# A change to a kernel

A Trainium2 kernel in raw Bass. Each change is traced through the code before it is run; then its result is given, and at the end why.

## The inputs

From the reference program:

~~~python
kernel_name = 'mk_adj_preln_d4_adj_r2_84b14e'
~~~

The reference program's inputs, by name, type and shape:

~~~text
x: float32 [8, 1024, 128]
adj: float32 [1024, 1024]
L0_gnn_Wg0: float32 [128, 128]
L0_gnn_bg0: float32 [128]
L0_gnn_Wg1: float32 [128, 128]
L0_gnn_bg1: float32 [128]
L0_gnn_Wih: float32 [4, 512, 128]
L0_gnn_Whh: float32 [4, 512, 128]
L0_gnn_bih: float32 [4, 512]
L0_gnn_bhh: float32 [4, 512]
L1_gnn_W1: float32 [128, 128]
L1_gnn_b1: float32 [128]
L1_gnn_W2: float32 [128, 128]
L1_gnn_b2: float32 [128]
L2_gnn_W1: float32 [128, 256]
L2_gnn_W2: float32 [256, 512]
L2_gnn_W3: float32 [512, 128]
L3_gnn_W: float32 [128, 128]
L3_gnn_a: float32 [256, 1]
~~~

## The kernel

This version passes the check below. Parts that the changes do not touch are left out, as marked.

~~~python
from contextlib import ExitStack
import concourse.bass as bass
import numpy as np
from concourse import mybir
P = 128
B = 8
N = 1024
C = N // P
F = 128
HALF = 512
SKIPS = 4
TINY = 1e-20
NOTHING = 1e-30
# ... lines 14 to 23 left out
class Stage:
# ... lines 25 to 32 left out
    def sb(self, name, *shape):
        return self.ctx.enter_context(self.nc.sbuf_tensor(f"{self.name}_{name}", list(shape), F32))
    def ps(self, name, *shape):
        return self.ctx.enter_context(self.nc.psum_tensor(f"{self.name}_{name}", list(shape), F32))
    def sem(self, name):
        self.sems.append(self.nc.alloc_semaphore(f"{self.name}_{name}"))
        return self.sems[-1]
    def block(self):
        return self.ctx.enter_context(self.nc.Block())
def in_order(eng, sem, base=0):
    count = [0]
    def step(ins, wait=True):
        count[0] += 1
        ins.then_inc(sem, 1)
        if wait:
            eng.wait_ge(sem, base + count[0])
        return count[0]
    return step
# ... lines 51 to 54 left out
def transpose_adjacency(nc, adj, ident_d, adjT_d):
    with Stage(nc, "at") as st:
        a = st.sb("a", P, C, N)
        t = st.sb("t", P, C, N)
        ident = st.sb("ident", P, P)
        ps = st.ps("ps", P, 2, HALF)
        loaded, turned, copied, stored = (st.sem(x) for x in ("loaded", "turned", "copied", "stored"))
# ... lines 62 to 86 left out
def laplacian(nc, adj, adjT_d, ident_d, L_d, alone_d):
    with Stage(nc, "lp") as st:
# ... lines 89 to 92 left out
        ident, other = st.sb("ident", P, P), st.sb("other", P, P)
        rs, cs, dg, deg, guard, dinv, has = (st.sb(x, P, C) for x in ("rs", "cs", "dg", "deg", "guard", "dinv", "has"))
        ps = st.ps("ps", P, 2, HALF)
        loaded, chain, inverse, spread, stored = (st.sem(x) for x in ("loaded", "chain", "inverse", "spread", "stored"))
        guarded, rooted, root = st.sem("guarded"), st.sem("rooted"), st.sb("root", P, C)
        block = st.block()
        @block.scalar
        def _(act):
            act.wait_ge(guarded, 1)
            nc.scalar.activation(root[:], guard[:], ACT.Sqrt).then_inc(rooted, 1)
# ... lines 103 to 121 left out
        def _(dve):
            step = in_order(dve, chain)
            dve.wait_ge(loaded, 48)
            step(nc.vector.reduce_sum(rs[:], a[:], AX), wait=False)
# ... lines 126 to 129 left out
            step(nc.vector.tensor_tensor(deg[:], rs[:], cs[:], ALU.add))
            step(nc.vector.tensor_tensor(deg[:], deg[:], dg[:], ALU.subtract))
            step(nc.vector.tensor_scalar(has[:], deg[:], 0.0, None, ALU.is_gt))
            nc.vector.tensor_scalar(guard[:], deg[:], NOTHING, None, ALU.max).then_inc(guarded, 1)
            dve.wait_ge(rooted, 1)
            step(nc.vector.reciprocal(rs[:], root[:]))
            step(nc.vector.tensor_tensor(rs[:], rs[:], guard[:], ALU.mult))
            step(nc.vector.tensor_tensor(rs[:], rs[:], root[:], ALU.add))
            step(nc.vector.tensor_scalar(rs[:], rs[:], 0.5, None, ALU.mult))
            step(nc.vector.reciprocal(guard[:], rs[:]))
# ... lines 140 to 144 left out
                step(nc.vector.scalar_tensor_tensor(out=blk, in0=ident[:], scalar=deg[:, c:c + 1], in1=blk,
                                                    op0=ALU.mult, op1=ALU.add))
            dve.wait_ge(spread, 1)
            step(nc.vector.tensor_copy(drow[:], ps[:].rearrange("p a b -> p (a b)")))
            for c in range(C):
                last = nc.vector.scalar_tensor_tensor(out=a[:, c, :], in0=a[:, c, :], scalar=dinv[:, c:c + 1],
                                                      in1=drow[:], op0=ALU.mult, op1=ALU.mult)
                step(last)
            nc.vector.memset(tmp[:, 0:1], 0.0).then_inc(inverse, 1)
            step(nc.vector.tensor_tensor(t[:], a[:], a[:], ALU.mult))
            step(nc.vector.tensor_scalar(other[:], ident[:], -1.0, 1.0, ALU.mult, ALU.add))
            for c in range(C):
                step(nc.vector.tensor_tensor(t[:, c, c * P:(c + 1) * P], t[:, c, c * P:(c + 1) * P], other[:], ALU.mult))
# ... lines 158 to 163 stand in the diff
        V = st.sb("V", P, C, N)
        R, Rs = st.sb("R", P, N), st.sb("Rs", P, N)
        ident, nswap = st.sb("ident", P, P), st.sb("nswap", P, P)
# ... lines 167 to 191 stand in the diff
            for g in range(PANELS):
                with eng.Fori(0, PANEL - (g == PANELS - 1)) as i:
                    body(g // 2, i, i + (g % 2) * PANEL)
                if g < PANELS - 1:
                    end(g)
        def pieces(s):
            return [(x, min(x + HALF, N)) for x in range(s, N, HALF)]
        @block.sync
        def _(sp):
# ... lines 201 to 207 stand in the diff
            sp.dma_start(DE_d[1:2, :], E[0:1, :]).then_inc(stored, 16)
            sp.dma_start(DE_d[2:3, :], TAU[0:1, :]).then_inc(stored, 16)
            sp.wait_ge(stored, 64)
        @block.scalar
        def _(act):
            act.wait_ge(loaded, 48)
            act.wait_ge(dcol, 1)
            act.sem_inc(row_ready, 1)
            def weights(j, col):
                act.wait_ge(row_ready, j + 1)
                nc.scalar.copy(pick[:], col.to_broadcast([P, P])).then_inc(picked, 1)
                act.wait_ge(cx_ps, j + 1)
                nc.scalar.copy(cf[:, 0:1], ps_c[:, 0:1]).then_inc(cx_ready, 1)
            def body(b, i, jj):
                j = jj + b * P
                weights(j, ident[:, bass.ds(jj, 1)])
                nc.scalar.copy(hot[:, 0:1], ident[:, bass.ds(i, 1)])
# ... lines 225 to 234 stand in the diff
                nc.scalar.copy(Rs[:, s:N], ps_x[:, 0:N - s]).then_inc(swap_kept, 1)
            panels(act, body, end)
            weights(N - 1, ident[:, P - 1:P])
        @block.tensor
        def _(pe):
            def fetch(b, j):
                s = b * P
                pe.wait_ge(picked, j + 1)
                for lo, hi in pieces(s):
                    nc.tensor.matmul(ps_x[:, lo - s:hi - s], pick[:], A[:, b, lo:hi], start=True, stop=False)
                pe.wait_ge(r_done, j + 1)
                nc.tensor.matmul(ps_c[:, 0:1], nswap[:], R[:, bass.ds(j, 1)], start=True, stop=True).then_inc(cx_ps, 1)
                pe.wait_ge(cx_ready, j + 1)
                for lo, hi in pieces(s):
                    last = nc.tensor.matmul(ps_x[:, lo - s:hi - s], cf[:, 0:1].to_broadcast([P, P]), R[:, lo:hi], start=False, stop=True)
                last.then_inc(row_ready, 1)
            def body(b, i, jj):
# ... lines 252 to 269 stand in the diff
                s = g // 2 * P
                pe.wait_ge(r_done, (g + 1) * PANEL + 1)
                for lo, hi in pieces(s):
                    last = nc.tensor.matmul(ps_x[:, lo - s:hi - s], nswap[:], R[:, lo:hi], start=True, stop=True)
                last.then_inc(swapped, 1)
                pe.wait_ge(swap_kept, g + 1)
                for k, c in enumerate(range((g + 1) // 2, C)):
                    ps = ps_p if k % 2 else ps_x
                    if k >= 2:
                        pe.wait_ge(updated, updates[g] + k - 1)
                    for lo, hi in pieces(s):
                        last = nc.tensor.matmul(ps[:, lo - s:hi - s], Rs[:, c * P:(c + 1) * P], R[:, lo:hi], start=True, stop=True)
                    last.then_inc(update_ps, 1)
                pe.wait_ge(cleared, g + 1)
            pe.wait_ge(loaded, 48)
            panels(pe, body, end)
            fetch(C - 1, N - 1)
# ... lines 287 to 294 stand in the diff
            nc.vector.tensor_scalar(nswap[:, PANEL:P], ident[:, 0:PANEL], -1.0, None, ALU.mult)
            nc.vector.memset(R[:], 0.0).then_inc(r_done, 1)
            def body(b, i, jj):
                j = jj + b * P
                s = b * P
                W = N - s
                base = j * CHAIN
                count = [0]
                made = [0]
                def link(ins):
                    count[0] += 1
                    ins.then_inc(chain, 1)
                    return count[0]
                def need(n):
                    dve.wait_ge(chain, base + n)
                def products(n):
                    for _ in range(n):
                        k = made[0]
                        if k == C - b:
# ... lines 314 to 381 stand in the diff
                s = g // 2 * P
                for k, c in enumerate(range((g + 1) // 2, C)):
                    ps = ps_p if k % 2 else ps_x
                    dve.wait_ge(update_ps, updates[g] + k + 1)
                    nc.vector.tensor_tensor(A[:, c, s:N], A[:, c, s:N], ps[:, 0:N - s], ALU.add).then_inc(updated, 1)
                nc.vector.memset(R[:], 0.0).then_inc(cleared, 1)
# ... lines 388 to 394 stand in the diff
SUBS = SEG_ROWS // SUB
def eigenvalues(nc, DE_d, index_d, lam_d):
    with Stage(nc, "ev") as st:
        ROWS = SUB + 2
        D, E, E2, sq = (st.sb(x, P, N) for x in ("D", "E", "E2", "sq"))
        U = st.sb("U", P, SEGMENTS, SUBS * ROWS, 2 * C)
        DL = st.sb("DL", P, SEGMENTS, SEG_ROWS, C)
        M = st.sb("M", P, SEGMENTS * SUBS, ROWS, C)
        last2 = st.sb("last2", P, SEGMENTS, 2, 2 * C)
        t1, t2 = st.sb("t1", P, SEGMENTS, 2 * C), st.sb("t2", P, SEGMENTS, 2 * C)
        size = st.sb("size", P, SEGMENTS, 2 * C * 2)
        top = st.sb("top", P, SEGMENTS, C)
        mix = st.sb("mix", P, SEGMENTS, 2, C)
        m1 = st.sb("m1", P, 2, 2, C)
        idx, lo, mid, nmid, cnt, mtop = (st.sb(x, P, C) for x in ("idx", "lo", "mid", "nmid", "cnt", "mtop"))
        width, bound = st.sb("width", P, 1), st.sb("bound", P, 1)
        loaded, chain, asked, shifted, minors, signs, products, found, stored = (
            st.sem(x) for x in ("loaded", "chain", "asked", "shifted", "minors", "signs", "products", "found", "stored"))
# ... lines 413 to 416 left out
        def _(sp):
            for t, src in ((D, DE_d[0:1, :]), (E, DE_d[1:2, :])):
# ... lines 419 to 421 left out
            sp.dma_start(lam_d, lo[:]).then_inc(stored, 16)
            sp.wait_ge(stored, 16)
        @block.scalar
        def _(act):
            act.wait_ge(loaded, 48)
            with act.Fori(0, BITS) as it:
                act.wait_ge(asked, it + 1)
                for g in range(C):
                    last = nc.scalar.activation(DL[:, :, :, g], D[:].rearrange("p (s r) -> p s r", s=SEGMENTS), ACT.Identity, bias=nmid[:, g:g + 1])
# ... lines 431 to 434 left out
        def _(pool):
            with pool.Fori(0, BITS) as it:
                pool.wait_ge(signs, it + 1)
                nc.gpsimd.tensor_tensor(pairs, after_, before_, ALU.mult).then_inc(products, 1)
        @block.vector
        def _(dve):
            dve.wait_ge(loaded, 48)
            step = in_order(dve, chain)
            step(nc.vector.scalar_tensor_tensor(out=sq[:], in0=D[:], scalar=-1.0, in1=D[:], op0=ALU.mult, op1=ALU.max))
            step(nc.vector.scalar_tensor_tensor(out=E2[:], in0=E[:], scalar=-1.0, in1=E[:], op0=ALU.mult, op1=ALU.max))
# ... lines 445 to 447 left out
            step(nc.vector.tensor_scalar(bound[:], bound[:], 1.00001, NOTHING, ALU.mult, ALU.add))
            step(nc.vector.tensor_scalar(width[:], bound[:], 2.0, None, ALU.mult))
            step(nc.vector.memset(lo[:], 0.0))
            step(nc.vector.tensor_scalar(lo[:], lo[:], bound[:], None, ALU.subtract))
            step(nc.vector.memset(E2[:, 0:1], 0.0))
            step(nc.vector.scalar_tensor_tensor(out=E2[:, 1:N], in0=E[:, 0:N - 1], scalar=-1.0, in1=E[:, 0:N - 1],
# ... lines 454 to 460 left out
            with dve.Fori(0, BITS) as it:
                step = in_order(dve, chain, base=it * per_pass + last_setup)
                step(nc.vector.tensor_scalar(width[:], width[:], 0.5, None, ALU.mult))
                step(nc.vector.tensor_scalar(mid[:], lo[:], width[:], None, ALU.add))
# ... lines 465 to 469 left out
                for b in range(SUBS):
                    for r in range(SUB):
                        i, row = b * SUB + r, b * ROWS + r + 2
                        step(nc.vector.tensor_tensor(t2[:], U[:, :, row - 2, :], e2[:, :, i:i + 1].to_broadcast([P, SEGMENTS, 2 * C]), ALU.mult), wait=False)
                        step(nc.vector.tensor_tensor(k2(t1[:]), k2(U[:, :, row - 1, :]), DL[:, :, i:i + 1, :].to_broadcast(two), ALU.mult))
                        step(nc.vector.tensor_tensor(U[:, :, row, :], t1[:], t2[:], ALU.add))
# ... lines 476 to 481 left out
                    step(nc.vector.tensor_scalar(top[:], top[:], NOTHING, None, ALU.add))
                    step(nc.vector.reciprocal(top[:], top[:]))
                    step(nc.vector.tensor_tensor(flat(to), flat(rows), top[:].rearrange("p s (o g) -> p s o g", o=1).to_broadcast([P, SEGMENTS, 4, C]), ALU.mult))
                for s in range(SEGMENTS - 1):
# ... lines 486 to 489 left out
                    step(nc.vector.scalar_tensor_tensor(out=mtop[:], in0=m1[:, 0, 0], scalar=NOTHING, in1=m1[:, 0, 1], op0=ALU.add, op1=ALU.max))
                    step(nc.vector.reciprocal(mtop[:], mtop[:]))
# ... lines 492 to 495 left out
                dve.wait_ge(products, it + 1)
# ... lines 497 to 499 left out
                step(nc.vector.scalar_tensor_tensor(out=lo[:], in0=cnt[:], scalar=width[:], in1=lo[:], op0=ALU.mult, op1=ALU.add))
            nc.vector.scalar_tensor_tensor(out=lo[:], in0=width[:].to_broadcast([P, C]), scalar=0.5, in1=lo[:],
                                           op0=ALU.mult, op1=ALU.add).then_inc(found, 1)
STRETCHES = N // LEAF
TORN = LEVELS + 1
RECORD = 2 * LEAF + 3 * TORN
def pivots(nc, DE_d, lam_d, torn_d, F_d, B_d):
    with Stage(nc, "pv") as st:
        K = TORN * C
        D, E, E2, aE = st.sb("D", P, N), st.sb("E", P, N), st.sb("E2", P, N + 1), st.sb("aE", P, STRETCHES + 1)
# ... lines 510 to 518 left out
        loaded, chain, free = st.sem("loaded"), st.sem("chain"), st.sem("free")
        run = [st.sem(f"run{x}") for x in "fb"]
        full = [st.sem(f"full{x}") for x in "fb"]
        stored = [[st.sem(f"stored{x}{i}") for i in range(2)] for x in "fb"]
# ... lines 523 to 525 left out
        def _(sp):
            sp.dma_start(D[:], DE_d[0:1, :].to_broadcast([P, N])).then_inc(loaded, 16)
            sp.dma_start(E[:], DE_d[1:2, :].to_broadcast([P, N])).then_inc(loaded, 16)
            sp.dma_start(lam[:], lam_d).then_inc(loaded, 16)
            sp.dma_start(torn[:], torn_d.to_broadcast([P, STRETCHES + 1, TORN])).then_inc(loaded, 16)
            for t in range(STRETCHES):
# ... lines 532 to 537 left out
                sp.sem_inc(free, 1)
        @block.vector
        def _(dve):
            dve.sem_inc(free, 2)
            for x in range(2):
                dve.sem_inc(run[x], 1)
# ... lines 544 to 573 left out
            with dve.Fori(0, STRETCHES // 2) as pair:
                for half in range(2):
                    base = [pair * (2 * LINKS) + (half * LINKS + 1)] * 2
                    count = [0, 0]
                    def link(x, make):
                        dve.wait_ge(run[x], base[x] + count[x])
                        make().then_inc(run[x], 1)
                        count[x] += 1
# ... lines 582 to 611 left out
def eigenvectors(nc, DE_d, lam_d, tear_d, pf_d, pb_d, X_d, sign_d):
    with Stage(nc, "vc") as st:
# ... lines 614 to 617 left out
        D, nE, nEs, E2, Eb, Sg, mask, tmp = (st.sb(x, P, N) for x in ("D", "nE", "nEs", "E2", "Eb", "Sg", "mask", "tmp"))
        torn, ones = st.sb("torn", P, N), st.sb("ones", P, N)
        lam, nlam, rf, rb, uf, ub, gmin, nrm, nrmi, root, zE, tt, res, flag, sgn, thr = (
# ... lines 621 to 623 left out
        loaded, chain, pivots_in, masks, used, norms, roots, xready, xstored, done, stored = (
            st.sem(x) for x in ("loaded", "chain", "pivots", "masks", "used", "norms", "roots", "xready", "xstored", "done", "stored"))
        block = st.block()
        @block.sync
        def _(sp):
            sp.dma_start(D[:], DE_d[0:1, :].to_broadcast([P, N])).then_inc(loaded, 16)
# ... lines 630 to 651 left out
        def _(act):
            act.wait_ge(norms, 1)
            nc.scalar.activation(root[:], nrm[:], ACT.Sqrt).then_inc(roots, 1)
        @block.vector
        def _(dve):
# ... lines 657 to 659 left out
            def vectors(step):
                wide = lambda t: t[:].rearrange("p (i o) -> p i o", o=1).to_broadcast([P, N, C])
                step(nc.vector.reciprocal(Fq[:], Fq[:]), wait=False)
# ... lines 663 to 704 left out
            nc.vector.tensor_scalar(nrm[:], nrm[:], NOTHING, None, ALU.max).then_inc(norms, 1)
# ... lines 706 to 751 left out
def layer_norm(nc, dve, step, x, h, sq, stat, var_ready, root_ready, turn):
    mean, var, root = stat[:, 0, :], stat[:, 1, :], stat[:, 2, :]
# ... lines 754 to 760 left out
    dve.wait_ge(root_ready, turn)
# ... lines 762 to 767 left out
def graph_convolutions(nc, x_d, adjT_d, ident_d, Wg0, bg0, Wg1, bg1, hT_d):
    with Stage(nc, "gc") as st:
        adjT = st.sb("adjT", P, C, N)
        ident = st.sb("ident", P, P)
# ... lines 772 to 778 left out
        consts, loaded, chain, var_ready, root_ready, normed, turned, hT_ready, y_ps, y_ready, z_ps, z_ready, stored = (
            st.sem(n) for n in ("consts", "loaded", "chain", "var", "root", "normed", "turned", "hT", "yps", "y", "zps", "z", "stored"))
        sent = st.sem("sent")
# ... lines 782 to 793 left out
        def _(pool):
            pool.sem_inc(sent, 1)
            for b in range(B):
# ... lines 797 to 799 left out
                pool.sem_inc(sent, 1)
        @block.tensor
        def _(pe):
            pe.sem_inc(turned, 1)
# ... lines 804 to 828 left out
        def _(act):
            act.sem_inc(z_ready, 1)
            with act.Fori(0, B) as b:
                act.wait_ge(var_ready, b + 1)
                nc.scalar.activation(stat[:, 2, :], stat[:, 1, :], ACT.Sqrt).then_inc(root_ready, 1)
# ... lines 834 to 839 left out
        def _(dve):
            dve.sem_inc(y_ready, 1)
# ... lines 842 to 857 left out
def lstms(nc, hT_d, x_d, ident_d, Wih, Whh, bih, bhh, out_d):
    with Stage(nc, "ls") as st:
# ... lines 860 to 862 left out
        ident = st.sb("ident", P, P)
        bi, bh, bias = (st.sb(n, P, SKIPS * 4) for n in ("bi", "bh", "bias"))
        gates = st.sb("gates", P, 4, HALF)
        cell, hid, prod, tc = (st.sb(n, P, HALF) for n in ("cell", "hid", "prod", "tc"))
# ... lines 867 to 869 left out
        loaded, w_ps, w_ready, b_ready, g_ps, g_ready, cells, tanhs, hids, xin, back, summed, stored, zeroed = (
            st.sem(n) for n in ("loaded", "wps", "w", "bias", "gps", "gates", "cells", "tanhs", "hids", "xin", "back", "summed", "stored", "zeroed"))
        chain = st.sem("chain")
# ... lines 873 to 932 left out
        def _(act):
            act.sem_inc(g_ready, 1)
# ... lines 935 to 949 left out
        def _(dve):
            dve.sem_inc(hids, 1)
# ... lines 952 to 957 left out
            for p in range(1, SKIPS + 1):
                n, units, _ = plans[p - 1]
                with dve.Fori(0, units) as u:
                    for k in range(p):
# ... lines 962 to 965 left out
                        else:
                            nc.vector.tensor_tensor(prod[:, 0:n], gates[:, 0, 0:n], gates[:, 2, 0:n], ALU.mult).then_inc(chain, 1)
                            nc.vector.tensor_tensor(cell[:, 0:n], gates[:, 1, 0:n], cell[:, 0:n], ALU.mult).then_inc(chain, 1)
                            dve.wait_ge(chain, u * (2 * (p - 1)) + (sum(plans[q][1] * 2 * q for q in range(p - 1)) + 2 * k))
                            nc.vector.tensor_tensor(cell[:, 0:n], cell[:, 0:n], prod[:, 0:n], ALU.add).then_inc(cells, 1)
# ... lines 971 to 977 left out
def reflector_blocks(nc, V_d, DE_d, ident_d, upper_d, VT_d, W_d):
    with Stage(nc, "rb") as st:
        V = st.sb("V", P, C, N)
        VT = st.sb("VT", P, 2, N)
        ident, upper = st.sb("ident", P, P), st.sb("upper", P, P)
        tau, ntau = st.sb("tau", P, C), st.sb("ntau", P, C)
        A, AT, A2, A2T, TT, W = (st.sb(n, P, C, P) for n in ("A", "AT", "A2", "A2T", "TT", "W"))
        ps = [st.ps(f"ps{i}", P, C, P) for i in range(3)]
        loaded, chain, made, taken, turned, copied, stored = (
            st.sem(n) for n in ("loaded", "chain", "made", "taken", "turned", "copied", "stored"))
        vstored = [st.sem(f"vstored{i}") for i in range(2)]
# ... lines 989 to 993 left out
        def _(sp):
            sp.dma_start(V[:], V_d).then_inc(loaded, 16)
            sp.dma_start(ident[:], ident_d).then_inc(loaded, 16)
            sp.dma_start(upper[:], upper_d).then_inc(loaded, 16)
            with nc.allow_non_contiguous_dma(reason="tau as columns"):
                sp.dma_start(tau[:], DE_d[2:3, :].rearrange("o (c p) -> p (o c)", p=P)).then_inc(loaded, 16)
# ... lines 1000 to 1003 left out
            sp.dma_start(W_d[0], W[:]).then_inc(stored, 16)
# ... lines 1005 to 1009 left out
        def _(pe):
# ... lines 1011 to 1015 left out
            last.then_inc(made, 1)
# ... lines 1017 to 1019 left out
            last.then_inc(made, 1)
            pe.wait_ge(taken, 2)
            for r in range(ROUNDS):
# ... lines 1023 to 1028 left out
                last.then_inc(made, 1)
                for k in range(C):
                    last = nc.tensor.matmul(ps[1][:, k, :], a[:, k, :], at[:, k, :], start=True, stop=True)
                last.then_inc(made, 1)
# ... lines 1033 to 1035 left out
                last.then_inc(made, 1)
# ... lines 1037 to 1039 left out
            last.then_inc(made, 1)
# ... lines 1041 to 1049 left out
        def _(dve):
# ... lines 1051 to 1053 left out
            dve.wait_ge(made, 1)
            step(nc.vector.tensor_tensor(A[:], ps[0][:], bc(upper), ALU.mult))
            nc.vector.tensor_tensor(A[:], A[:], col(ntau), ALU.mult).then_inc(taken, 1)
            dve.wait_ge(made, 2)
# ... lines 1058 to 1060 left out
            for r in range(ROUNDS):
                b, bt = (A2, A2T) if r % 2 == 0 else (A, AT)
                dve.wait_ge(made, 3 * r + 4)
                nc.vector.tensor_copy(b[:], ps[0][:]).then_inc(taken, 1)
                nc.vector.tensor_copy(bt[:], ps[1][:]).then_inc(taken, 1)
                dve.wait_ge(made, 3 * r + 5)
                if r < ROUNDS - 1:
                    nc.vector.tensor_tensor(TT[:], TT[:], ps[2][:], ALU.add).then_inc(taken, 1)
                else:
                    step(nc.vector.tensor_tensor(TT[:], TT[:], ps[2][:], ALU.add))
                    nc.vector.tensor_tensor(TT[:], TT[:], col(tau), ALU.mult).then_inc(taken, 1)
            dve.wait_ge(made, 3 + 3 * ROUNDS)
            nc.vector.tensor_copy(W[:], ps[0][:]).then_inc(taken, 1)
# ... lines 1074 to 1079 left out
def apply_reflectors(nc, name, forward, V_d, VT_d, W_d, src_d, x_d, alone_d, out_d):
    with Stage(nc, name) as st:
        V, VT, G = (st.sb(n, P, C, N) for n in ("V", "VT", "G"))
        W = st.sb("W", P, C, P)
# ... lines 1084 to 1088 left out
        loaded, xin, chain, var_ready, root_ready, normed, w1_ps, w1_ready, w2_ps, w2_ready, prod, applied, summed, stored = (
            st.sem(n) for n in ("loaded", "xin", "chain", "var", "root", "normed", "w1ps", "w1", "w2ps", "w2", "prod", "applied", "summed", "stored"))
        block = st.block()
        order = list(range(C)) if forward else list(reversed(range(C)))
        before = [sum(C - q for q in order[:i]) for i in range(C + 1)]
# ... lines 1094 to 1096 left out
        def _(sp):
            sp.dma_start(V[:], V_d).then_inc(loaded, 16)
            sp.dma_start(VT[:], VT_d.rearrange("k p n -> p k n")).then_inc(loaded, 16)
            sp.dma_start(W[:], W_d[0 if forward else 1]).then_inc(loaded, 16)
# ... lines 1101 to 1116 left out
        if forward:
            @block.scalar
            def _(act):
                with act.Fori(0, B) as b:
                    act.wait_ge(var_ready, b + 1)
                    nc.scalar.activation(stat[:, 2, :], stat[:, 1, :], ACT.Sqrt).then_inc(root_ready, 1)
        @block.tensor
        def _(pe):
# ... lines 1125 to 1127 left out
            for i, k in enumerate(order):
# ... lines 1129 to 1139 left out
                for c in range(k, C):
# ... lines 1141 to 1146 left out
                    last.then_inc(prod, 1)
        @block.vector
        def _(dve):
            if forward:
                dve.sem_inc(normed, 1)
                with dve.Fori(0, B) as b:
# ... lines 1153 to 1156 left out
                    nc.vector.tensor_scalar(G[:, :, bass.ds(b * F, F)], h[:], 0.0, None, ALU.max).then_inc(normed, 1)
                dve.wait_ge(normed, B + 1)
            dve.wait_ge(loaded, 16 * n_loads)
            for i, k in enumerate(order):
# ... lines 1161 to 1164 left out
                for c in range(k, C):
                    n = before[i] + c - k
                    dve.wait_ge(prod, n + 1)
                    nc.vector.tensor_tensor(G[:, c, :], G[:, c, :], flat(ps[2 + n % 2]), ALU.subtract).then_inc(applied, 1)
            if not forward:
# ... lines 1170 to 1174 left out
                with dve.Fori(0, B) as b:
                    dve.wait_ge(xin, b * 16 + 16)
                    nc.vector.tensor_tensor(x[:], x[:], G[:, :, bass.ds(b * F, F)], ALU.add).then_inc(summed, 1)
def lone_nodes(nc, x_d, alone_d, ident_d, W1, b1, W2, b2, out_d):
    with Stage(nc, "ln") as st:
        ident, w1, w2 = (st.sb(n, P, P) for n in ("ident", "w1", "w2"))
# ... lines 1181 to 1185 left out
        consts, xin, chain, var_ready, root_ready, normed, turned, hT_ready, z_ps, z_ready, o_ps, summed, stored = (
            st.sem(n) for n in ("consts", "xin", "chain", "var", "root", "normed", "turned", "hT", "zps", "z", "ops", "summed", "stored"))
# ... lines 1188 to 1221 left out
        def _(act):
            act.wait_ge(consts, 96)
            with act.Fori(0, B) as b:
                act.wait_ge(var_ready, b + 1)
                nc.scalar.activation(stat[:, 2, :], stat[:, 1, :], ACT.Sqrt).then_inc(root_ready, 1)
# ... lines 1227 to 1243 left out
def spectral_layers(nc, X_d, sign_d, F_d, ident_d, W1, b1, W2, b2, out_d):
    with Stage(nc, "sl") as st:
        X, S, G, O = (st.sb(n, P, C, N) for n in ("X", "S", "G", "O"))
        sign = st.sb("sign", P, C)
        ident, w1, w2 = (st.sb(n, P, P) for n in ("ident", "w1", "w2"))
# ... lines 1249 to 1251 left out
        loaded, signed, turned, copied, a_ps, a_ready, h_ps, h_ready, o_ps, o_ready, r_ps, r_ready, stored = (
            st.sem(n) for n in ("loaded", "signed", "turned", "copied", "aps", "a", "hps", "h", "ops", "o", "rps", "r", "stored"))
# ... lines 1254 to 1328 left out
def squared_adjacency_layers(nc, x_d, adjT_d, W1, W2, W3, out_d):
    H1, H2 = 2, 4
    with Stage(nc, "sq") as st:
# ... lines 1332 to 1338 left out
        consts, xin, chain, squared, var_ready, root_ready, normed, made, uT_ready, z1_ready, u2_ready, z2_ready, y3_ready, summed, stored = (
            st.sem(n) for n in ("consts", "xin", "chain", "squared", "var", "root", "normed", "made", "uT", "z1", "u2", "z2", "y3", "summed", "stored"))
# ... lines 1341 to 1356 left out
        def _(pe):
            pe.wait_ge(consts, 64)
            pe.wait_ge(squared, 1)
            with pe.Fori(0, B) as b:
# ... lines 1361 to 1364 left out
                last.then_inc(made, 1)
                pe.wait_ge(uT_ready, b + 1)
                pe.wait_ge(summed, b + 1)
                for g in range(2):
# ... lines 1369 to 1371 left out
                    last.then_inc(made, 1)
                pe.wait_ge(z1_ready, b * 2 + 2)
                for i in range(H1):
# ... lines 1375 to 1378 left out
                    last.then_inc(made, 1)
                pe.wait_ge(u2_ready, b * H1 + H1)
                for q in range(H2):
# ... lines 1382 to 1385 left out
                    last.then_inc(made, 1)
# ... lines 1387 to 1391 left out
                last.then_inc(made, 1)
# ... lines 1393 to 1397 left out
                last.then_inc(made, 1)
# ... lines 1399 to 1429 left out
def graph_attention(nc, x_d, adj, ident_d, W, a, out_d):
    with Stage(nc, "ga") as st:
        NM, E, PT = (st.sb(n, P, C, N) for n in ("NM", "E", "PT"))
        ident, w = st.sb("ident", P, P), st.sb("w", P, F)
# ... lines 1434 to 1540 left out
def program(nc, t, out):
# ... lines 1542 to 1545 left out
    V, DE, lam, X, sign = scratch("V", P, C, N), scratch("DE", 3, N), scratch("lam", P, C), scratch("X", P, C, N), scratch("sign", P, C)
    VT, W, G, G2 = scratch("VT", C, P, N), scratch("W", 2, P, C, P), scratch("G", P, C, N), scratch("G2", P, C, N)
# ... lines 1548 to 1597 left out
~~~

## The check

Each version is built for the chip and then run in the instruction-level simulator with its race detector on. The run must end, and the outputs must be finite and agree with the reference within bounds. A version can fail by a data race, a semaphore race, a deadlock, NaN or inf, wrong values, a read of memory that it has not written, or a refusal by the build. The simulator fills memory that was never written with NaN and refuses most reads of bytes that still belong to an earlier tile.

## Change 1, to the kernel above

~~~diff
--- before.py
+++ after.py
@@ -158,6 +158,7 @@
             step(nc.vector.reduce_sum(cs[:], t[:], AX))
             nc.vector.tensor_scalar(cs[:], cs[:], 0.0, None, ALU.is_equal).then_inc(inverse, 1)
 PANEL = 64
+FACTS = 6
 def tridiagonalise(nc, L_d, ident_d, step_d, V_d, DE_d):
     with Stage(nc, "tr") as st:
         A = st.sb("A", P, C, N)
@@ -167,25 +168,28 @@
         after = st.sb("after", P, 2 * N)
         pick = st.sb("pick", P, P)
         hot = st.sb("hot", P, 2)
-        row, v, D, E, TAU = (st.sb(x, P, N) for x in ("row", "v", "D", "E", "TAU"))
+        v = st.sb("v", P, N)
+        fact, facts = st.sb("fact", P, FACTS), st.sb("facts", P, N, FACTS)
+        D, E, TAU, RS, T1, T2 = (st.sb(x, P, N) for x in ("D", "E", "TAU", "RS", "T1", "T2"))
         junk = st.sb("junk", P, 2, N)
-        pcol = st.sb("pcol", P, C)
+        pcol, pcol_v = st.sb("pcol", P, C), st.sb("pcolv", P, C)
         one = st.sb("one", P, 1)
         cf = st.sb("cf", P, 2)
-        sc = st.sb("sc", P, 24)
+        sc = st.sb("sc", P, 16)
         ps_x = st.ps("px", P, 2 * HALF)
         ps_p = st.ps("pp", P, 2 * HALF)
         ps_v = st.ps("pv", P, C)
         ps_c = st.ps("pc", P, 2)
-        (loaded, picked, row_ready, chain, nn_ready, root_ready, v_ready, v_ps, kept, rv_ready, cx_ps, cx_ready, cp_ps, cp_ready,
-         hot_ready, prod, p_ready, r_done, swapped, swap_kept, update_ps, updated, cleared, dcol, stored) = (
-            st.sem(x) for x in ("loaded", "picked", "row", "chain", "nn", "root", "v", "vps", "kept", "rv", "cxps", "cx", "cpps", "cp",
-                                "hot", "prod", "p", "rdone", "swapped", "swapkept", "updps", "updated", "cleared", "dcol", "stored"))
-        (alpha, xx, nn, root, ab, flag, sgn, rs, vb, beta, kv, sg2, tau, um, t1, t2, t3, nr, rv, um2, ck) = (
-            sc[:, i:i + 1] for i in range(21))
+        (loaded, picked, row_ready, chain, nn_ready, root_ready, x_ready, pv_ready, tau_ready, noted, v_ps, kept, rv_ready, cx_ps, cx_ready, cp_ps, cp_ready,
+         hot_ready, prod, p_ready, r_done, swapped, swap_kept, update_ps, updated, cleared, finish, dcol, stored) = (
+            st.sem(x) for x in ("loaded", "picked", "row", "chain", "nn", "root", "x", "pv", "tau", "noted", "vps", "kept", "rv", "cxps", "cx", "cpps", "cp",
+                                "hot", "prod", "p", "rdone", "swapped", "swapkept", "updps", "updated", "cleared", "finish", "dcol", "stored"))
+        alpha, xx, root, amb, tau = (fact[:, i:i + 1] for i in range(1, FACTS))
+        nn, flag, sgn, kv, um, vv, rvv, rvx, rv, htau, ck = (sc[:, i:i + 1] for i in range(11))
         block = st.block()
-        CHAIN = 28
+        CHAIN = 17
         PANELS = N // PANEL
+        LATE = 2
         prods = [sum(P * (C - q) for q in range(b)) for b in range(C)]
         updates = [sum(C - (q + 1) // 2 for q in range(g)) for g in range(PANELS)]
         def panels(eng, body, end):
@@ -201,7 +205,6 @@
             sp.dma_start(A[:], chunked(L_d)).then_inc(loaded, 16)
             sp.dma_start(ident[:], ident_d).then_inc(loaded, 16)
             sp.dma_start(after[:], step_d.to_broadcast([P, 2 * N])).then_inc(loaded, 16)
-            sp.wait_ge(kept, N - 1)
             sp.wait_ge(dcol, 2)
             sp.dma_start(V_d, V[:]).then_inc(stored, 16)
             sp.dma_start(DE_d[0:1, :], D[0:1, :]).then_inc(stored, 16)
@@ -225,10 +228,12 @@
                 nc.scalar.copy(hot[:, 1:2], ident[:, bass.ds(i + PANEL, 1)]).then_inc(hot_ready, 1)
                 act.wait_ge(nn_ready, j + 1)
                 nc.scalar.activation(root, nn, ACT.Sqrt).then_inc(root_ready, 1)
+                act.wait_ge(v_ps, j + 1)
+                nc.scalar.copy(V[:, b:C, bass.ds(j, 1)], ps_v[:, b:C].rearrange("p (c o) -> p c o", o=1)).then_inc(kept, 1)
                 act.wait_ge(cp_ps, j + 1)
                 nc.scalar.copy(cf[:, 1:2], ps_c[:, 1:2]).then_inc(cp_ready, 1)
-                act.wait_ge(v_ps, j + 1)
-                nc.scalar.copy(V[:, b:C, bass.ds(j, 1)], ps_v[:, b:C].rearrange("p (c o) -> p c o", o=1)).then_inc(kept, 1)
+                act.wait_ge(tau_ready, j + 1)
+                nc.scalar.copy(facts[:, bass.ds(j, 1), :], fact[:].rearrange("p (o f) -> p o f", o=1)).then_inc(noted, 1)
             def end(g):
                 s = g // 2 * P
                 act.wait_ge(swapped, g + 1)
@@ -252,18 +257,19 @@
                 j = jj + b * P
                 s = b * P
                 fetch(b, j)
+                pe.wait_ge(x_ready, j + 1)
+                for c in range(b, C):
+                    last = nc.tensor.matmul(ps_v[:, c:c + 1], v[0:1, c * P - s:(c + 1) * P - s], one[0:1, :], start=True, stop=True)
+                last.then_inc(v_ps, 1)
                 pe.wait_ge(rv_ready, j + 1)
                 nc.tensor.matmul(ps_c[:, 1:2], nswap[:], rv, start=True, stop=True).then_inc(cp_ps, 1)
                 pe.wait_ge(cp_ready, j + 1)
                 for lo, hi in pieces(s):
                     nc.tensor.matmul(ps_p[:, lo - s:hi - s], cf[:, 1:2].to_broadcast([P, P]), R[:, lo:hi], start=True, stop=False)
-                pe.wait_ge(v_ready, j + 1)
                 for c in range(b, C):
-                    last = nc.tensor.matmul(ps_v[:, c:c + 1], v[0:1, c * P:(c + 1) * P], one[0:1, :], start=True, stop=True)
-                last.then_inc(v_ps, 1)
-                for c in range(b, C):
-                    pe.wait_ge(prod, jj * (C - b) + (prods[b] + c - b + 1))
-                    last = nc.tensor.matmul(ps_p[:, (c - b) * P:(c - b + 1) * P], pcol[:, c:c + 1].to_broadcast([P, P]), ident[:],
+                    if c in (b, max(b, C - LATE)):
+                        pe.wait_ge(pv_ready, 2 * j + (1 if c < C - LATE else 2))
+                    last = nc.tensor.matmul(ps_p[:, (c - b) * P:(c - b + 1) * P], pcol_v[:, c:c + 1].to_broadcast([P, P]), ident[:],
                                             start=False, stop=(c == C - 1 or (c - b) % 4 == 3))
                 last.then_inc(p_ready, 1)
             def end(g):
@@ -287,8 +293,7 @@
         @block.vector
         def _(dve):
             nc.vector.memset(one[:], 1.0)
-            nc.vector.memset(E[:], 0.0)
-            nc.vector.memset(TAU[:], 0.0)
+            nc.vector.memset(facts[:], 0.0)
             nc.vector.memset(V[:], 0.0).then_inc(dcol, 1)
             dve.wait_ge(loaded, 48)
             nc.vector.tensor_scalar(nswap[:, 0:PANEL], ident[:, PANEL:P], -1.0, None, ALU.mult)
@@ -314,68 +319,69 @@
                             return
                         if k >= 2:
                             dve.wait_ge(prod, jj * (C - b) + (prods[b] + k - 1))
-                        nc.vector.tensor_tensor_reduce(out=junk[:, k % 2, 0:W], in0=A[:, b + k, s:N], in1=v[:, s:N], scale=1.0, scalar=0.0,
+                        nc.vector.tensor_tensor_reduce(out=junk[:, k % 2, 0:W], in0=A[:, b + k, s:N], in1=v[:, 0:W], scale=1.0, scalar=0.0,
                                                        op0=ALU.mult, op1=ALU.add, accum_out=pcol[:, b + k:b + k + 1]).then_inc(prod, 1)
                         made[0] += 1
+                def complete(lo, hi):
+                    if lo < hi:
+                        dve.wait_ge(prod, jj * (C - b) + (prods[b] + hi - b))
+                        nc.vector.scalar_tensor_tensor(out=pcol_v[:, lo:hi].rearrange("p (c o) -> p c o", o=1), in0=A[:, lo:hi, bass.ds(j + 1, 1)],
+                                                       scalar=amb, in1=pcol[:, lo:hi].rearrange("p (c o) -> p c o", o=1),
+                                                       op0=ALU.mult, op1=ALU.add).then_inc(pv_ready, 1)
                 dve.wait_ge(row_ready, j + 2)
-                link(nc.vector.tensor_copy(alpha, ps_x[:, bass.ds(jj + 1, 1)]))
-                n_row = link(nc.vector.tensor_tensor(row[:, 0:W], ps_x[:, 0:W], after[:, bass.ds((N - 2) - jj, W)], ALU.mult))
-                link(nc.vector.tensor_copy(D[:, bass.ds(j, 1)], ps_x[:, bass.ds(jj, 1)]))
-                need(n_row)
-                n_xx = link(nc.vector.tensor_tensor_reduce(out=junk[:, 0, 0:W], in0=row[:, 0:W], in1=row[:, 0:W], scale=1.0,
+                nc.vector.tensor_tensor(v[:, 0:W], ps_x[:, 0:W], after[:, bass.ds((N - 2) - jj, W)], ALU.mult).then_inc(x_ready, 1)
+                n_al = link(nc.vector.tensor_copy(fact[:, 0:2], ps_x[:, bass.ds(jj, 2)]))
+                dve.wait_ge(x_ready, j + 1)
+                n_xx = link(nc.vector.tensor_tensor_reduce(out=junk[:, 0, 0:W], in0=v[:, 0:W], in1=v[:, 0:W], scale=1.0,
                                                            scalar=0.0, op0=ALU.mult, op1=ALU.add, accum_out=xx))
-                link(nc.vector.tensor_scalar(sg2, alpha, 0.0, 2.0, ALU.is_ge, ALU.mult))
-                link(nc.vector.scalar_tensor_tensor(out=ab, in0=alpha, scalar=-1.0, in1=alpha, op0=ALU.mult, op1=ALU.max))
+                n_sg = link(nc.vector.tensor_scalar(sgn, alpha, 0.0, 2.0, ALU.is_ge, ALU.mult))
                 need(n_xx)
-                n_nn = link(nc.vector.scalar_tensor_tensor(out=nn, in0=alpha, scalar=alpha, in1=xx, op0=ALU.mult, op1=ALU.add))
+                nc.vector.scalar_tensor_tensor(out=nn, in0=alpha, scalar=alpha, in1=xx, op0=ALU.mult, op1=ALU.add).then_inc(nn_ready, 1)
+                n_sg = link(nc.vector.tensor_scalar(sgn, sgn, -1.0, None, ALU.add))
                 link(nc.vector.tensor_scalar(flag, xx, NOTHING, None, ALU.is_gt))
-                need(n_nn)
-                nc.vector.tensor_scalar(nn, nn, NOTHING, None, ALU.max).then_inc(nn_ready, 1)
-                link(nc.vector.tensor_scalar(sgn, sg2, -1.0, None, ALU.add))
+                n_rv = link(nc.vector.tensor_tensor_reduce(out=junk[:, 1, 0:W], in0=R[:, s:N], in1=v[:, 0:W], scale=1.0, scalar=0.0,
+                                                           op0=ALU.mult, op1=ALU.add, accum_out=rvx))
+                products(1)
+                need(n_rv)
                 dve.wait_ge(root_ready, j + 1)
-                n_vb = link(nc.vector.tensor_tensor(vb, ab, root, ALU.add))
-                need(n_vb)
-                n_rs = link(nc.vector.reciprocal(rs, vb))
-                need(n_rs)
-                n_rs = link(nc.vector.tensor_scalar(rs, rs, sgn, flag, ALU.mult, ALU.mult))
-                need(n_rs)
-                n_v = link(nc.vector.tensor_scalar(v[:, s:N], row[:, 0:W], rs, None, ALU.mult))
-                n_t1 = link(nc.vector.tensor_tensor(t1, rs, rs, ALU.mult))
-                need(n_v)
-                nc.vector.tensor_copy(v[:, bass.ds(j + 1, 1)], flag).then_inc(v_ready, 1)
-                n_t3 = link(nc.vector.reciprocal(t3, root))
-                dve.wait_ge(v_ready, j + 1)
-                nc.vector.tensor_tensor_reduce(out=row[:, 0:W], in0=R[:, s:N], in1=v[:, s:N], scale=1.0, scalar=0.0,
-                                               op0=ALU.mult, op1=ALU.add, accum_out=rv).then_inc(rv_ready, 1)
-                n_t2 = link(nc.vector.tensor_scalar(t2, t1, xx, 1.0, ALU.mult, ALU.add))
+                n_amb = link(nc.vector.scalar_tensor_tensor(out=amb, in0=root, scalar=sgn, in1=alpha, op0=ALU.mult, op1=ALU.add))
                 products(1)
-                need(n_t2)
-                n_tau = link(nc.vector.reciprocal(tau, t2))
-                n_nr = link(nc.vector.scalar_tensor_tensor(out=nr, in0=t3, scalar=nn, in1=root, op0=ALU.mult, op1=ALU.add))
+                need(n_amb)
+                nc.vector.scalar_tensor_tensor(out=rv, in0=R[:, bass.ds(j + 1, 1)], scalar=amb, in1=rvx, op0=ALU.mult, op1=ALU.add).then_inc(rv_ready, 1)
+                n_vv = link(nc.vector.scalar_tensor_tensor(out=vv, in0=amb, scalar=amb, in1=xx, op0=ALU.mult, op1=ALU.add))
                 products(1)
-                need(n_nr)
-                n_tau = link(nc.vector.tensor_scalar(tau, tau, 2.0, flag, ALU.mult, ALU.mult))
-                n_b = link(nc.vector.tensor_scalar(beta, nr, -0.5, sgn, ALU.mult, ALU.mult))
+                need(n_vv)
+                n_vv = link(nc.vector.tensor_scalar(vv, vv, NOTHING, None, ALU.max))
+                products(1)
+                need(n_vv)
+                n_vv = link(nc.vector.reciprocal(rvv, vv))
+                products(max(0, C - LATE - b - made[0]))
+                complete(b, C - LATE)
+                need(n_vv)
+                nc.vector.tensor_scalar(tau, rvv, 2.0, flag, ALU.mult, ALU.mult).then_inc(tau_ready, 1)
                 products(1)
                 dve.wait_ge(hot_ready, j + 1)
-                need(n_b)
-                n_um = link(nc.vector.tensor_scalar(um, hot[:, 1:2], tau, None, ALU.mult))
-                link(nc.vector.tensor_copy(TAU[:, bass.ds(j, 1)], tau))
-                n_b = link(nc.vector.tensor_tensor(beta, beta, alpha, ALU.subtract))
+                dve.wait_ge(tau_ready, j + 1)
+                link(nc.vector.tensor_scalar(um, hot[:, 1:2], tau, None, ALU.mult))
+                link(nc.vector.tensor_scalar(htau, tau, -0.5, None, ALU.mult))
                 products(C)
-                need(n_um)
-                n_um = link(nc.vector.tensor_scalar(um2, um, tau, -0.5, ALU.mult, ALU.mult))
-                need(n_b)
-                link(nc.vector.scalar_tensor_tensor(out=E[:, bass.ds(j, 1)], in0=beta, scalar=flag, in1=alpha, op0=ALU.mult, op1=ALU.add))
+                complete(max(b, C - LATE), C)
+                if b >= C - LATE:
+                    nc.vector.sem_inc(pv_ready, 1)
+                dve.wait_ge(v_ps, j + 1)
+                n_v = link(nc.vector.tensor_copy(v[:, bass.ds(jj + 1, 1)], amb))
+                need(n_v)
                 dve.wait_ge(p_ready, j + 1)
-                n_kv = link(nc.vector.tensor_tensor_reduce(out=junk[:, 1, 0:W], in0=v[:, s:N], in1=ps_p[:, 0:W], scale=1.0,
+                n_kv = link(nc.vector.tensor_tensor_reduce(out=junk[:, 1, 0:W], in0=v[:, 0:W], in1=ps_p[:, 0:W], scale=1.0,
                                                            scalar=0.0, op0=ALU.mult, op1=ALU.add, accum_out=kv))
                 n_u = link(nc.vector.scalar_tensor_tensor(out=R[:, s:N], in0=ps_p[:, 0:W], scalar=um, in1=R[:, s:N],
                                                           op0=ALU.mult, op1=ALU.add))
                 need(n_kv)
-                n_ck = link(nc.vector.scalar_tensor_tensor(out=ck, in0=um2, scalar=kv, in1=hot[:, 0:1], op0=ALU.mult, op1=ALU.add))
+                n_kv = link(nc.vector.tensor_scalar(kv, kv, htau, None, ALU.mult))
+                need(n_kv)
+                n_ck = link(nc.vector.scalar_tensor_tensor(out=ck, in0=um, scalar=kv, in1=hot[:, 0:1], op0=ALU.mult, op1=ALU.add))
                 need(n_ck)
-                nc.vector.scalar_tensor_tensor(out=R[:, s:N], in0=v[:, s:N], scalar=ck, in1=R[:, s:N],
+                nc.vector.scalar_tensor_tensor(out=R[:, s:N], in0=v[:, 0:W], scalar=ck, in1=R[:, s:N],
                                                op0=ALU.mult, op1=ALU.add).then_inc(r_done, 1)
                 assert count[0] == CHAIN, count[0]
             def end(g):
@@ -388,7 +394,35 @@
                 dve.wait_ge(cleared, g + 1)
             panels(dve, body, end)
             dve.wait_ge(row_ready, N + 1)
-            nc.vector.tensor_copy(D[:, N - 1:N], ps_x[:, P - 1:P]).then_inc(dcol, 1)
+            dve.wait_ge(noted, N - 1)
+            dve.wait_ge(kept, N - 1)
+            ALPHA, XX, ROOT, AMB = (facts[:, :, i] for i in range(1, 5))
+            step = in_order(dve, finish)
+            nc.vector.tensor_copy(D[:], facts[:, :, 0])
+            step(nc.vector.tensor_tensor(TAU[:], facts[:, :, 5], AMB, ALU.mult))
+            nc.vector.tensor_copy(D[:, N - 1:N], ps_x[:, P - 1:P])
+            step(nc.vector.tensor_tensor(TAU[:], TAU[:], AMB, ALU.mult))
+            step(nc.vector.tensor_scalar(RS[:], AMB, 0.0, None, ALU.is_equal))
+            step(nc.vector.tensor_tensor(RS[:], RS[:], AMB, ALU.add))
+            step(nc.vector.reciprocal(RS[:], RS[:]))
+            for c in range(C):
+                step(nc.vector.tensor_tensor(V[:, c], V[:, c], RS[:], ALU.mult), c == C - 1)
+            for c in range(C):
+                lo, hi = max(c * P - 1, 0), (c + 1) * P - 1
+                step(nc.vector.tensor_tensor(V[:, c, lo:hi], V[:, c, lo:hi], ident[:, lo - c * P + 1:P], ALU.add), c == C - 1)
+            step(nc.vector.tensor_scalar(T1[:], ROOT, 1e-15, None, ALU.max))
+            step(nc.vector.reciprocal(T1[:], T1[:]))
+            step(nc.vector.tensor_tensor(T2[:], ALPHA, ALPHA, ALU.mult))
+            step(nc.vector.tensor_tensor(T2[:], T2[:], XX, ALU.add))
+            step(nc.vector.tensor_tensor(T2[:], T2[:], T1[:], ALU.mult))
+            step(nc.vector.tensor_tensor(T2[:], T2[:], ROOT, ALU.add))
+            step(nc.vector.tensor_scalar(T1[:], ALPHA, 0.0, 2.0, ALU.is_ge, ALU.mult))
+            step(nc.vector.tensor_scalar(T1[:], T1[:], -1.0, -0.5, ALU.add, ALU.mult))
+            step(nc.vector.tensor_tensor(T2[:], T2[:], T1[:], ALU.mult))
+            step(nc.vector.tensor_tensor(T2[:], T2[:], ALPHA, ALU.subtract))
+            step(nc.vector.tensor_scalar(T1[:], XX, NOTHING, None, ALU.is_gt))
+            step(nc.vector.tensor_tensor(T2[:], T2[:], T1[:], ALU.mult))
+            nc.vector.tensor_tensor(E[:], T2[:], ALPHA, ALU.add).then_inc(dcol, 1)
 BITS = 27
 SEGMENTS, SUB = 16, 16
 SEG_ROWS = N // SEGMENTS
~~~

### Trace

1. The hunks in order.
 - `FACTS = 6` is added. `row` goes, and `fact`, `facts`, `RS`, `T1`, `T2`, `pcol_v` come. `sc` is cut into 11 names. The semaphores `x_ready`, `pv_ready`, `tau_ready`, `noted`, `finish` arrive and `v_ready` goes. `CHAIN` becomes 17 and `LATE` is 2.
 - Sync loses `wait_ge(kept, N - 1)`.
 - ScalarE copies `ps_v` into `V` before it copies `ps_c`, then copies `fact` into `facts`.
 - TensorE makes `ps_v` early from `v` and gates the last matmuls on `pv_ready`.
 - VectorE's setup memsets `facts`. Its body keeps x unscaled in `v[:, 0:W]`. A new tail builds D, TAU, V and E.

2. Space. `A` and `V` take 64 KiB, `R` and `Rs` 8, `after` 8, `v` 4, `facts` 24, the six rows 24, `junk` 8, and small tiles about 2. That is near 142 KiB, far below the limit.

3. Does the chain count agree with 17? The links are: copy of `fact`, `xx`, `sgn`, `sgn` again, `flag`, `n_rv`, `n_amb`, `vv`, max, reciprocal, `um`, `htau`, `n_v`, `n_kv`, `n_u`, scaled `kv`, `n_ck`. The total is 17, so the assertion holds.

4. Indices. At j=0, `fact[:, 0:2]` takes ps_x columns 0 and 1, which are D and alpha. At jj=127 with b=0 it takes 127 and 128 with W=1024. The last trip has b=7, i=62, jj=126 and takes 126 and 127 with W=128. All are in bounds, and so is `v[:, jj+1]`.

5. `pv_ready`. For b=0, four single products are made, then 6-0-4=2 more. `complete(0, 6)` waits for six products and gives 2j+1. After `products(C)`, `complete(6, 8)` gives 2j+2. TensorE waits at c=0 for 2j+1 and at c=6 for 2j+2. For b=3, four are made and `complete(3, 6)` needs three. For b=7 the first `complete` is empty, the second gives one and `sem_inc` gives the other. `sem_inc` may fire before `complete` ends, but TensorE waits there only for 2j+2, which needs both. The counts agree.

6. Can the engines deadlock? At j, VectorE gives `x_ready`, TensorE gives `v_ps`, ScalarE gets `nn_ready`, gives root, and copies V. VectorE gives `rv_ready`, TensorE `cp_ps`, ScalarE `cp_ready`. `tau_ready` lets ScalarE store the facts and start the next weights. VectorE's `p_ready` needs only things already given. No cycle appears.

7. Is `fact` overwritten before ScalarE has stored it? VectorE's next write waits for `row_ready` j+3, which needs `cx_ready` from a ScalarE copy behind the `facts` copy in its strict FIFO. This is closed. Within a panel, `ps_x` is likewise not rewritten until the pick that follows `tau_ready`, after VectorE has read it.

8. Is `v[:, jj+1]` overwritten under readers? TensorE's readers are closed by `wait_ge(v_ps, j + 1)`. The products reading `v` are closed by the wait for all C-b products in the second `complete`. The `junk` slots are closed too: slot 0's `n_xx` by `need(n_xx)`, slot 1's `n_rv` by `need(n_rv)` before the second product, later ones by the `k >= 2` wait.

9. Order of VectorE's small values at the body's start. The issue order is: `v` with `x_ready`; `n_al` writes `fact[:, 0:2]`; wait `x_ready`; `n_xx`; `n_sg` reads `alpha`. Does any wait cover `n_al` before `n_sg` reads it? At j=0, `x_ready` >= 1 is met by the `v` write, issued before `n_al`. `need(n_al)` (chain >= 1) does not occur. `need(n_xx)` comes only after `n_sg` is issued. So the write and the read of `alpha` have only `n_xx` between them and no semaphore. The removed code had `need(n_row)`, with the alpha copy before `n_row`, so that read was ordered.

10. The second `sgn` line. `n_sg` is chain 3, and the next wait is `need(n_xx)`, chain >= 2, which is met before `n_sg` finishes. Then `nn` is issued, and `tensor_scalar(sgn, sgn, -1.0, ...)` reads and rewrites `sgn` in place. No `need(n_sg)` precedes it. The old text wrote `sg2`, then passed `need(n_nn)` before reading it. The same gap repeats on every trip.

11. Does distance excuse it? The Trainium skill (VectorE, on DRAIN) says a same-engine read-after-write is not made safe by the drain, and that one intervening DVE op removed the stale read in its measurements. So on silicon the values may well be right. A race detector looks for an ordering, though, and the kernel before the change guards the same distance elsewhere: `if k >= 2: dve.wait_ge(prod, ...)` protects `junk[:, k % 2]` two instructions apart. That suggests distance two needs a wait.

12. PSUM neighbours. ScalarE's copy of `ps_v` can now overlap the matmul into `ps_c[:, 1:2]`, since TensorE waits only on `rv_ready`, not on `kept`. Formerly that matmul came before `ps_v` was made. `ps_v` is 32 bytes and `ps_c` 8. Whether they share a bank depends on the allocator, which the printed lines do not show. If they do, it is a bank conflict.

13. The other small values. `nn` reads `alpha` and `xx` behind `need(n_xx)`. `amb` reads `sgn` behind `need(n_rv)`. `rv`, `vv`, `rvv` and `tau` each have their need. `um` and `htau` follow `tau_ready` and precede `need(n_v)`. `ck` follows the need for the scaled `kv`. These are closed.

14. Numbers. With x unscaled, tau is 2/(amb²+xx), and the tail multiplies by AMB twice. V is divided by AMB, with zero replaced by one, and the identity is added at row j+1: for c=0 columns 0..126 meet `ident[:, 1:128]`, for c=1 columns 127..254 meet all 128. E becomes -sgn·root under the flag, alpha otherwise. Column N-1 is zero from the memset. The values look right and finite.

15. The tail. `D` is copied, then the waited TAU step completes behind it in the FIFO before `D[:, N-1:N]` is rewritten. V follows `kept` and sync follows `dcol` 2. This covers the removed `kept` wait.

16. Weighing. Arithmetic, counts and indices hold. The unordered accesses are `alpha` at `n_sg` and `sgn` at its in-place update, met first on trip j=0 on every schedule. The possible bank overlap of `ps_v` and `ps_c` comes second and points the same way. The forecast is a data race, with doubt over whether the detector accepts two same-engine instructions one apart.

Verdict before the run: it fails with a data race (chance of passing: 35 in 100).

### Result

The version failed with a data race.

~~~text
RaceCondition: Single-core race (core 0)
READ(tr_fact) without proper synchronization with prior op WRITE(tr_fact) which is DVE instruction #84, but this READ is only synchronized with DVE instructions through #83.
Prior Instruction I-2113 : DVE TensorCopy out=[dt.float32@tr_fact_set:[[6, 128], [1, 2]]] in=[dt.float32@tr_px_set:R[DVE_tmp_2116][[1024, 128], [1, 2]]]  update:S[tr_chain]++1
Current Instruction I-2122 : DVE TensorScalarPtr out=[dt.float32@tr_sc_set+2:[[16, 128], [1, 1]]] in=[dt.float32@tr_fact_set+1:[[6, 128], [1, 1]], 0, 2] op0=AluOpType.is_ge reverse0=False op1=AluOpType.mult reverse1=False apply_transpose=False is_tensor_scalar_addr=False is_scalar_tensor_tensor=False is_tensor_tensor_scan=False negate_second_output=False  update:S[tr_chain]++1
~~~

## Trying a fix

Step 9 found it: instruction #84 is `n_al`, the copy into `tr_fact`, and the `is_ge` read of `alpha` is covered only through #83, the `x_ready` write. Step 10's in-place `sgn` update has the same gap. Each needs a wait on `chain`.

~~~diff
--- before.py
+++ after.py
@@ -335,6 +335,7 @@
                 n_xx = link(nc.vector.tensor_tensor_reduce(out=junk[:, 0, 0:W], in0=v[:, 0:W], in1=v[:, 0:W], scale=1.0,
                                                            scalar=0.0, op0=ALU.mult, op1=ALU.add, accum_out=xx))
+                need(n_al)
                 n_sg = link(nc.vector.tensor_scalar(sgn, alpha, 0.0, 2.0, ALU.is_ge, ALU.mult))
-                need(n_xx)
+                need(n_sg)
                 nc.vector.scalar_tensor_tensor(out=nn, in0=alpha, scalar=alpha, in1=xx, op0=ALU.mult, op1=ALU.add).then_inc(nn_ready, 1)
                 n_sg = link(nc.vector.tensor_scalar(sgn, sgn, -1.0, None, ALU.add))
~~~

`need(n_al)` orders the `alpha` read behind link 1. `need(n_sg)` waits for link 3, so it covers `xx` at link 2 as well as the `sgn` update. No link is added and `CHAIN` stays 17; both waits count only increments already issued, so neither can block. The remaining risk is a fault the first message hid: the possible shared bank of `ps_v` and `ps_c`, or the new tail. Chance of passing: 83 in 100.

The patched version passed the check.

The pass confirms that waits at the `alpha` read and the in-place `sgn` update suffice for the check; the patched version was not run on a chip. Both waits are real orderings. `need(n_sg)` stands before `nn`, so `nn`, and with it `nn_ready`, also waits for the first `sgn` write, which `nn` does not read. The rest of the change stays. Neither edit was run alone, so the run does not prove the `sgn` wait necessary.

## Why change 1 failed

The deciding rule comes from the message: program order on DVE is not synchronisation, so a wait must reach the producer's increment or that of a later VectorE compute instruction, or an explicit drain must stand between the two. In the kernel before the change, `need(n_row)` (chain 2) covered the alpha copy (chain 1), and `need(n_nn)` covered `sg2`.

On a chip, harm is unlikely. The Trainium skill's VectorE page measured that one intervening DVE op removes the stale read, and `n_xx` or `nn` stands between each pair. The page still says that the drain does not make such reads safe. This code was not run on a chip.

The trace in hindsight. Step 9 decided it, and it holds.

Step 11's doubt, whether the detector accepts one instruction in between, is settled: it does not. Step 10's `sgn` gap was not reported, since the run stopped earlier; the patched version closes it with `need(n_sg)`. Step 12's overlap of `ps_v` and `ps_c` rested on an allocation that is not printed. Those lines are unchanged in the patched version, which passed, so the check did not object.

To carry over. When VectorE instructions are reordered or a `need` is dropped, check for each read or overwrite of a value that some wait before it reaches the increment of the earlier instruction that wrote the value (for an overwrite, also of the earlier instructions that read it), or of a later compute instruction on that engine, or that an explicit drain stands between; a wait met by the instruction issued just before the producer does not cover it.
